# A change to a kernel

A Trainium2 kernel in Tile for eight cores. Each change is traced through the code before it is run; then its result is given, and at the end why.

## The inputs

From the reference program:

~~~python
kernel_name = 'mk_xattn_seq_d2_seqx_r4_6cfafa'
~~~

The reference program's inputs, by name, type and shape, before any split over the cores:

~~~text
x: bfloat16 [16, 256, 512]
ctx_2048: bfloat16 [16, 256, 512]
mask_1x1xSxS2_fc1: bfloat16 [1, 1, 256, 256]
mask_Bx1xSxS2_ff1: bfloat16 [16, 1, 256, 256]
L0_xattn_ln1_s: bfloat16 [512]
L0_xattn_ln1_b: bfloat16 [512]
L0_xattn_w_qkv: bfloat16 [512, 1536]
L0_xattn_b_qkv: bfloat16 [1536]
L0_xattn_w_ao: bfloat16 [512, 512]
L0_xattn_b_ao: bfloat16 [512]
L0_xattn_ln2_s: bfloat16 [512]
L0_xattn_ln2_b: bfloat16 [512]
L0_xattn_w_q: bfloat16 [512, 512]
L0_xattn_b_q: bfloat16 [512]
L0_xattn_w_kv: bfloat16 [512, 1024]
L0_xattn_b_kv: bfloat16 [1024]
L0_xattn_w_co: bfloat16 [512, 512]
L0_xattn_b_co: bfloat16 [512]
L0_xattn_ln3_s: bfloat16 [512]
L0_xattn_ln3_b: bfloat16 [512]
L0_xattn_w1: bfloat16 [512, 2048]
L0_xattn_b1: bfloat16 [2048]
L0_xattn_w2: bfloat16 [2048, 512]
L0_xattn_b2: bfloat16 [512]
L1_xattn_theta_w: bfloat16 [128, 256]
L1_xattn_theta_b: bfloat16 [128]
L1_xattn_phi_w: bfloat16 [128, 256]
L1_xattn_phi_b: bfloat16 [128]
L1_xattn_g_w: bfloat16 [128, 256]
L1_xattn_g_b: bfloat16 [128]
L1_xattn_w_w: bfloat16 [256, 128]
L1_xattn_w_b: bfloat16 [256]
L1_xattn_bn_gamma: bfloat16 [256]
L1_xattn_bn_beta: bfloat16 [256]
L1_xattn_bn_mean: bfloat16 [256]
L1_xattn_bn_var: bfloat16 [256]
~~~

## The kernel

This version passes the check below. Lines that stand in the diff are not repeated here, as marked.

~~~python
import concourse.bass as bass
import concourse.tile as tile
from concourse import mybir
from concourse.masks import make_identity
F32 = mybir.dt.float32
BF = mybir.dt.bfloat16
AF = mybir.ActivationFunctionType
OP = mybir.AluOpType
CORES = ("core_a", "core_b", "hbm")
EPS = 1e-5
SHIFT = 20.0
SCALE = 1.0 / (32.0 ** 0.5)
ROWS = [
    ("L0_xattn_ln1_s", 4), ("L0_xattn_ln1_b", 4), ("L0_xattn_b_qkv", 12),
    ("L0_xattn_ln2_s", 4), ("L0_xattn_ln2_b", 4), ("L0_xattn_b_q", 4), ("L0_xattn_b_kv", 8),
    ("L0_xattn_ln3_s", 4), ("L0_xattn_ln3_b", 4), ("L0_xattn_b1", 16),
    ("L1_xattn_theta_b", 1), ("L1_xattn_w_b", 2), ("L1_xattn_bn_gamma", 2),
    ("L1_xattn_bn_beta", 2), ("L1_xattn_bn_mean", 2), ("L1_xattn_bn_var", 2),
]
def input_shard_spec():
    return {
        "x": (CORES, None, None),
        "ctx_2048": (CORES, None, None),
        "mask_Bx1xSxS2_ff1": (CORES, None, None, None),
    }
def kernel(tc, ins, outs):
    nc = tc.nc
    out = outs[0]
    g = {k.replace("L0_xattn_", "").replace("L1_xattn_", "l1_"): v for k, v in ins.items()}
    with tc.sbuf_pool(name="const", bufs=1) as C, tc.sbuf_pool(name="big", bufs=1) as BIG, tc.sbuf_pool(name="work", bufs=2) as W, \
            tc.psum_pool(name="ps_sc", bufs=2) as PSC, tc.psum_pool(name="ps_cx", bufs=1) as PCX, tc.psum_pool(name="ps_dn", bufs=1) as PDN, \
# ... lines 32 to 137 stand in the diff
            ps = pj(BF, 1024)
            for kt in range(2):
                for qt in range(2):
# ... lines 141 to 147 stand in the diff
        q2T = C.tile([128, 4, 512], BF, name="q2T")
        k2T = C.tile([128, 4, 512], BF, name="k2T")
        v2 = C.tile([128, 4, 512], BF, name="v2")
        def projT(dst, m, w, c0, src, t0, n, bias, eng):
            ps = pj()
            for k in range(4):
                nc.tensor.matmul(ps[:, 0:n], lhsT=w[:, k, c0:c0 + 128], rhs=src[:, k, t0:t0 + n],
                                 start=(k == 0), stop=(k == 3))
            if eng == "act":
                nc.scalar.activation(dst[:, m, t0:t0 + n], ps[:, 0:n], AF.Identity, bias=bias)
            else:
                nc.vector.tensor_scalar(dst[:, m, t0:t0 + n], ps[:, 0:n], bias, None, op0=OP.add)
        def projN(dst, tt, w, c0, src, eng):
            ps = pj()
            for k in range(4):
                nc.tensor.matmul(ps[:], lhsT=src[:, k, tt * 128:(tt + 1) * 128], rhs=w[:, k, c0:c0 + 512],
                                 start=(k == 0), stop=(k == 3))
            if eng == "act":
# ... lines 166 to 176 stand in the diff
        onehot = C.tile([128, 4, 32], BF, name="onehot")
        nc.vector.memset(onehot[:], 0.0)
        nc.vector.memset(onehot[:, 0, :], 1.0)
        nc.vector.memset(onehot[:, 0, 1:4], 0.0)
        for j in range(1, 4):
            nc.vector.memset(onehot[:, j, j:j + 1], 1.0)
        sel = C.tile([128, 4, 128], BF, name="sel")
        for j in range(4):
# ... lines 185 to 247 stand in the diff
            nc.vector.tensor_tensor(out_bc[:], ps[:], bc[bname][:], op=OP.add)
        ctxT = C.tile([128, 4, 512], BF, name="ctxT")
        ctx2T = C.tile([128, 4, 512], BF, name="ctx2T")
        bao = C.tile([128, 512], BF, name="bao")
        bco = C.tile([128, 512], BF, name="bco")
        x1 = C.tile([128, 4, 512], BF, name="x1")
# ... lines 254 to 297 stand in the diff
            for f in range(16):
                ps = pj()
                for k in range(4):
# ... lines 301 to 306 stand in the diff
                for f in range(16):
                    nc.tensor.matmul(ps[:], lhsT=hT[:, f, tt * 128:(tt + 1) * 128], rhs=w2[:, f, :],
                                     start=(f == 0), stop=(f == 15))
                nc.vector.tensor_tensor(x1[:, tt, :], ps[:], x1[:, tt, :], op=OP.add)
        pgT = C.tile([128, 2, 256], BF, name="pgT")
        wwT = C.tile([128, 256], BF, name="wwT")
        bns = C.tile([128, 2], F32, name="bns")
        cst = C.tile([128, 2], F32, name="cst")
        thb = C.tile([128, 1], BF, name="thb")
        AT = C.tile([128, 2, 2, 256], BF, name="AT")
        ob = C.tile([128, 2, 2], F32, name="ob")
        def l1_weights():
            ps = pj(BF, 1024)
            for ct in range(2):
                for w in range(2):
# ... lines 322 to 337 stand in the diff
                nc.vector.tensor_scalar(wws[:, t, :], ww[:, t, :], bns[:, t:t + 1], None, op0=OP.mult)
            ps = pj(BF, 1024)
            for t in range(2):
# ... lines 341 to 348 stand in the diff
                    for ct in range(2):
                        nc.tensor.matmul(ps[:, mm * 256:(mm + 1) * 256],
                                         lhsT=c_sb[:, 2 * b + ct, m * 128:(m + 1) * 128], rhs=pgT[:, ct, :],
# ... lines 352 to 376 stand in the diff
            for t in range(2):
                ps = pj()
                for ct in range(2):
                    nc.tensor.matmul(ps[:], lhsT=AT[:, b, ct, t * 128:(t + 1) * 128], rhs=x1[:, 2 * b + ct, :],
                                     start=(ct == 0), stop=(ct == 1))
                nc.vector.scalar_tensor_tensor(y[:, t, :], ps[:], ob[:, b, t:t + 1], x1[:, 2 * b + t, :],
                                               op0=OP.add, op1=OP.add)
            with tc.collective(replica_groups=[list(range(8))], shared_outs=[every[b][:]], sems=1) as cc:
                (recv,) = cc.sems
                cc.remote_dma_broadcast_einops(every[b][:].rearrange("p r t n -> p r (t n)"),
                                               y[:].rearrange("p t n -> p (t n)"),
                                               remote_sem=recv, repeat="R p f -> S p R f")
                cc.wait_inc(recv, 16, acquire=[every[b][:]])
            ov = out.rearrange("(r b) (t p) n -> b r t p n", b=2, p=128)[b]
# ... lines 391 to 417 stand in the diff
~~~

## The check

Each version is built for the chip and then run in the instruction-level simulator with its race detector on. The run must end, and the outputs must be finite and agree with the reference within bounds. A version can fail by a data race, a semaphore race, a deadlock, NaN or inf, wrong values, a read of memory that it has not written, or a refusal by the build. The simulator fills memory that was never written with NaN and refuses most reads of bytes that still belong to an earlier tile. Tile gives a tile its slot at its first write; tiles of one tag take their slots in the order in which the code first writes them, while other ready work may be reordered; a deadlock over slots is found when the kernel is built.

## Change 1, to the kernel above

~~~diff
--- before.py
+++ after.py
@@ -32,106 +32,108 @@
             tc.psum_pool(name="ps_pj", bufs=2) as PPJ:
         def pj(dt=F32, w=512):
             return PPJ.tile([128, w], dt, name="pj", tag="pj")
+        nc.scalar.preload_act_table_set("natural_log_exp_and_others")
         x_sb = C.tile([128, 4, 512], BF, name="x_sb")
-        xv = ins["x"].rearrange("b (t p) h -> p (b t) h", p=128)
-        for t in range(4):
-            nc.sync.dma_start(out=x_sb[:, t, :], in_=xv[:, t, :])
-        rows = C.tile([128, 128], BF, name="rows")
-        nc.vector.memset(rows[:], 0.0)
+        xv = ins["x"].rearrange("b (t p) h -> p b t h", p=128)
+        for b in range(2):
+            nc.sync.dma_start(out=x_sb[:, 2 * b:2 * b + 2, :], in_=xv[:, b])
         rofs = {}
-        r = 0
-        for nm, n in ROWS:
-            rofs[nm.replace("L0_xattn_", "").replace("L1_xattn_", "l1_")] = r
-            nc.gpsimd.dma_start(out=rows[r:r + n, :], in_=ins[nm].rearrange("(j p) -> j p", p=128))
-            r += n
-        def wload(eng, nm, kt, n):
-            t = C.tile([128, kt, n], BF, name="w_" + nm)
-            eng.dma_start(out=t[:], in_=g[nm].rearrange("(k p) n -> p k n", p=128))
-            return t
+        rows = []
+        for gi_, names in enumerate((ROWS[:3], ROWS[3:])):
+            rt = C.tile([128, 128], BF, name=f"rows{gi_}")
+            nc.gpsimd.memset(rt[:], 0.0)
+            r = 0
+            for nm, n in names:
+                rofs[nm.replace("L0_xattn_", "").replace("L1_xattn_", "l1_")] = (gi_, r)
+                nc.scalar.dma_start(out=rt[r:r + n, :], in_=ins[nm].rearrange("(j p) -> j p", p=128))
+                r += n
+            rows.append(rt)
+        def kview(nm):
+            return g[nm].rearrange("(k p) n -> p k n", p=128)
         w_qkv = BIG.tile([128, 4, 1536], BF, name="w_qkv", tag="b0")
-        wq_v = g["w_qkv"].rearrange("(k p) n -> p k n", p=128)
         for c in range(3):
-            nc.sync.dma_start(out=w_qkv[:, :, c * 512:(c + 1) * 512], in_=wq_v[:, :, c * 512:(c + 1) * 512])
+            nc.sync.dma_start(out=w_qkv[:, :, c * 512:(c + 1) * 512], in_=kview("w_qkv")[:, :, c * 512:(c + 1) * 512])
         m1_nat = C.tile([128, 2, 256], BF, name="m1_nat")
-        nc.scalar.dma_start(out=m1_nat[:], in_=ins["mask_1x1xSxS2_fc1"].rearrange("a b (t p) k -> p (a b t) k", p=128))
+        nc.sync.dma_start(out=m1_nat[:], in_=ins["mask_1x1xSxS2_fc1"].rearrange("a b (t p) k -> p (a b t) k", p=128))
         c_sb = C.tile([128, 4, 512], BF, name="c_sb")
-        nc.scalar.dma_start(out=c_sb[:], in_=ins["ctx_2048"].rearrange("b (t p) h -> p (b t) h", p=128))
-        mB_nat = C.tile([128, 4, 256], BF, name="mB_nat")
-        nc.scalar.dma_start(out=mB_nat[:], in_=ins["mask_Bx1xSxS2_ff1"].rearrange("a b (t p) k -> p (a b t) k", p=128))
+        nc.sync.dma_start(out=c_sb[:], in_=ins["ctx_2048"].rearrange("b (t p) h -> p (b t) h", p=128))
         wA = BIG.tile([128, 4, 2048], BF, name="wA", tag="b1")
         w_kv, w_ao, w_q = wA[:, :, 0:1024], wA[:, :, 1024:1536], wA[:, :, 1536:2048]
-        nc.sync.dma_start(out=w_kv, in_=g["w_kv"].rearrange("(k p) n -> p k n", p=128))
-        nc.scalar.dma_start(out=w_ao, in_=g["w_ao"].rearrange("(k p) n -> p k n", p=128))
+        nc.sync.dma_start(out=w_kv, in_=kview("w_kv"))
+        nc.sync.dma_start(out=w_ao, in_=kview("w_ao"))
         bc = {}
         for nm, n in (("b_ao", 512), ("b_co", 512), ("b2", 512)):
             t = C.tile([128, n], BF, name="bc_" + nm)
-            nc.scalar.dma_start(out=t[:], in_=g[nm].rearrange("(a n) -> a n", a=1).broadcast_to([128, n]))
+            nc.sync.dma_start(out=t[:], in_=g[nm].rearrange("(a n) -> a n", a=1).broadcast_to([128, n]))
             bc[nm] = t
+        mB_nat = C.tile([128, 4, 256], BF, name="mB_nat")
+        nc.sync.dma_start(out=mB_nat[:], in_=ins["mask_Bx1xSxS2_ff1"].rearrange("a b (t p) k -> p (a b t) k", p=128))
+        nc.sync.dma_start(out=w_q, in_=kview("w_q"))
+        w_co = C.tile([128, 4, 512], BF, name="w_co")
+        nc.sync.dma_start(out=w_co[:], in_=kview("w_co"))
         bpg = C.tile([128, 256], BF, name="bpg")
-        nc.scalar.dma_start(out=bpg[:, 0:128], in_=g["l1_phi_b"].rearrange("(a n) -> a n", a=1).broadcast_to([128, 128]))
-        nc.scalar.dma_start(out=bpg[:, 128:256], in_=g["l1_g_b"].rearrange("(a n) -> a n", a=1).broadcast_to([128, 128]))
-        nc.sync.dma_start(out=w_q, in_=g["w_q"].rearrange("(k p) n -> p k n", p=128))
-        w_co = wload(nc.scalar, "w_co", 4, 512)
+        nc.sync.dma_start(out=bpg[:, 0:128], in_=g["l1_phi_b"].rearrange("(a n) -> a n", a=1).broadcast_to([128, 128]))
+        nc.sync.dma_start(out=bpg[:, 128:256], in_=g["l1_g_b"].rearrange("(a n) -> a n", a=1).broadcast_to([128, 128]))
         pgw = C.tile([128, 2, 256], BF, name="pgw")
-        nc.scalar.dma_start(out=pgw[:, 0, :], in_=g["l1_phi_w"][:, :])
-        nc.scalar.dma_start(out=pgw[:, 1, :], in_=g["l1_g_w"][:, :])
+        nc.sync.dma_start(out=pgw[:, 0, :], in_=g["l1_phi_w"][:, :])
+        nc.sync.dma_start(out=pgw[:, 1, :], in_=g["l1_g_w"][:, :])
         th_w = C.tile([128, 256], BF, name="th_w")
-        nc.scalar.dma_start(out=th_w[:], in_=g["l1_theta_w"][:, :])
+        nc.sync.dma_start(out=th_w[:], in_=g["l1_theta_w"][:, :])
         ww = C.tile([128, 2, 128], BF, name="ww")
-        nc.scalar.dma_start(out=ww[:], in_=g["l1_w_w"].rearrange("(t p) c -> p t c", p=128))
+        nc.sync.dma_start(out=ww[:], in_=g["l1_w_w"].rearrange("(t p) c -> p t c", p=128))
         w1 = C.tile([128, 4, 2048], BF, name="w1")
-        w1v = g["w1"].rearrange("(k p) n -> p k n", p=128)
         for c in range(2):
-            nc.sync.dma_start(out=w1[:, :, c * 1024:(c + 1) * 1024], in_=w1v[:, :, c * 1024:(c + 1) * 1024])
+            nc.sync.dma_start(out=w1[:, :, c * 1024:(c + 1) * 1024], in_=kview("w1")[:, :, c * 1024:(c + 1) * 1024])
         w2 = C.tile([128, 16, 512], BF, name="w2")
-        w2v = g["w2"].rearrange("(k p) n -> p k n", p=128)
         for c in range(2):
-            nc.sync.dma_start(out=w2[:, c * 8:(c + 1) * 8, :], in_=w2v[:, c * 8:(c + 1) * 8, :])
+            nc.sync.dma_start(out=w2[:, c * 8:(c + 1) * 8, :], in_=kview("w2")[:, c * 8:(c + 1) * 8, :])
         ident = C.tile([128, 128], BF, name="ident")
         make_identity(nc, ident[:])
         ones128 = C.tile([128, 128], BF, name="ones128")
         nc.vector.memset(ones128[:], 1.0)
         epsc = C.tile([128, 1], F32, name="epsc")
         nc.vector.memset(epsc[:], EPS)
-        vt = C.tile([128, 128], F32, name="vt")
-        ps = pj(BF, 1024)
-        nc.tensor.transpose(ps[:, 0:128], rows[:], ident[:])
-        nc.vector.tensor_copy(vt[:], ps[:, 0:128])
-        def vcol(nm, j=0):
-            o = rofs[nm] + j
-            return vt[:, o:o + 1]
-        def ln_norm(src, tiles, nm):
+        vts = [C.tile([128, 128], F32, name=f"vt{i}") for i in range(2)]
+        def load_vt(i):
+            ps = pj(BF, 1024)
+            nc.tensor.transpose(ps[:, 0:128], rows[i][:], ident[:])
+            nc.vector.tensor_copy(vts[i][:], ps[:, 0:128])
+        def vcol(nm, j=0, n=1):
+            gi, o = rofs[nm]
+            return vts[gi][:, o + j:o + j + n]
+        def ln_stats(src, tiles):
             n = len(tiles)
             st = W.tile([128, n, 6], F32, name="ln_st", tag="st")
             mv = W.tile([128, n, 2], F32, name="ln_mv", tag="mv")
             rs = W.tile([128, n, 1], F32, name="ln_rs", tag="rs")
-            xn = W.tile([128, n, 512], BF, name="ln_xn", tag="xn")
             for i, t in enumerate(tiles):
                 nc.vector.bn_stats(st[:, i, :], src[:, t, :])
                 nc.vector.bn_aggr(mv[:, i, :], st[:, i, :])
             nc.scalar.activation(rs[:], mv[:, :, 1:2], AF.Ln, bias=epsc[:, 0:1])
             nc.scalar.activation(rs[:], rs[:], AF.Exp, scale=-0.5)
+            return mv, rs
+        def ln_apply(src, tiles, mvrs):
+            mv, rs = mvrs
+            xn = W.tile([128, len(tiles), 512], BF, name="ln_xn", tag="xn")
             for i, t in enumerate(tiles):
                 nc.vector.tensor_scalar(xn[:, i, :], src[:, t, :], mv[:, i, 0:1], rs[:, i, :],
                                         op0=OP.subtract, op1=OP.mult)
             return xn
-        def ln_T(xn, n, dst, tok0, s_nm, b_nm):
-            w = n * 128
-            per = 1024 // w
-            for j0 in range(0, 4, per):
-                ps = pj(BF, 1024)
-                for jj in range(per):
-                    for i in range(n):
-                        o = jj * w + i * 128
-                        nc.tensor.transpose(ps[:, o:o + 128], xn[:, i, (j0 + jj) * 128:(j0 + jj + 1) * 128], ident[:])
-                for jj in range(per):
-                    j = j0 + jj
-                    nc.vector.tensor_scalar(dst[:, j, tok0:tok0 + w], ps[:, jj * w:(jj + 1) * w],
-                                            vcol(s_nm, j), vcol(b_nm, j), op0=OP.mult, op1=OP.add)
+        def ln_T(xn, dst, tok0, s_nm, b_nm):
+            ps = pj(BF, 1024)
+            for j in range(4):
+                for i in range(2):
+                    o = j * 256 + i * 128
+                    nc.tensor.transpose(ps[:, o:o + 128], xn[:, i, j * 128:(j + 1) * 128], ident[:])
+            for j in range(4):
+                nc.vector.tensor_scalar(dst[:, j, tok0:tok0 + 256], ps[:, j * 256:(j + 1) * 256],
+                                        vcol(s_nm, j), vcol(b_nm, j), op0=OP.mult, op1=OP.add)
         xT = W.tile([128, 4, 512], BF, name="xT", tag="xT")
+        sts = [ln_stats(x_sb, [2 * b, 2 * b + 1]) for b in range(2)]
+        xns = [ln_apply(x_sb, [2 * b, 2 * b + 1], sts[b]) for b in range(2)]
+        load_vt(0)
         for b in range(2):
-            xn1 = ln_norm(x_sb, [2 * b, 2 * b + 1], "1")
-            ln_T(xn1, 2, xT, b * 256, "ln1_s", "ln1_b")
+            ln_T(xns[b], xT, b * 256, "ln1_s", "ln1_b")
         mT_self = C.tile([128, 2, 256], BF, name="mT_self")
         mT_x = C.tile([128, 2, 2, 256], BF, name="mT_x")
         def mask_T(nat, t0, dst):
@@ -141,7 +143,6 @@
                     nc.tensor.transpose(ps[:, kt * 256 + qt * 128:kt * 256 + qt * 128 + 128],
                                         nat[:, t0 + qt, kt * 128:(kt + 1) * 128], ident[:])
             nc.vector.tensor_copy(dst, ps[:, 0:512].rearrange("p (k q) -> p k q", k=2))
-        mask_T(m1_nat, 0, mT_self[:])
         qT = C.tile([128, 4, 512], BF, name="qT")
         kT = C.tile([128, 4, 512], BF, name="kT")
         v = C.tile([128, 4, 512], BF, name="v")
@@ -166,11 +167,6 @@
                 nc.scalar.activation(dst[:, tt, :], ps[:], AF.Copy)
             else:
                 nc.vector.tensor_copy(dst[:, tt, :], ps[:])
-        for m in range(4):
-            projT(qT, m, w_qkv, m * 128, xT, 0, 512, vcol("b_qkv", m), "act")
-            projT(kT, m, w_qkv, 512 + m * 128, xT, 0, 512, vcol("b_qkv", 4 + m), "dve")
-        for tt in range(4):
-            projN(v, tt, w_qkv, 1024, xT, "act" if tt % 2 else "dve")
         chk = C.tile([128, 8], F32, name="chk")
         shift = C.tile([128, 1], F32, name="shift")
         nc.vector.memset(shift[:], -SHIFT)
@@ -185,63 +181,86 @@
             nc.vector.tensor_copy(sel[:, j, :].rearrange("p (h d) -> p h d", h=4),
                                   ident[:].rearrange("p (h d) -> p h d", h=4)[:, :, j:j + 1].broadcast_to([128, 4, 32]))
         cnt = {"u": 0, "g": 0}
-        def attn_hg(b, hg, q, k, vv, mT, num, den):
-            P = W.tile([128, 4, 2, 256], BF, name="P", tag="P", bufs=3)
-            for pr in range(2):
-                sc = PSC.tile([128, 2, 512], F32, name="sc", tag="sc")
-                for kt in range(2):
-                    for i in range(2):
-                        h0 = 32 * (2 * pr + i)
-                        nc.tensor.matmul(sc[:, i, kt * 256:(kt + 1) * 256],
-                                         lhsT=k[h0:h0 + 32, hg, b * 256 + kt * 128:b * 256 + kt * 128 + 128],
-                                         rhs=q[h0:h0 + 32, hg, b * 256:b * 256 + 256],
-                                         start=True, stop=True)
-                u = cnt["u"]
-                cnt["u"] += 1
-                Pv = P[:, 2 * pr:2 * pr + 2, :, :].rearrange("p h k q -> p h (k q)")
-                nc.scalar.activation(Pv, sc[:], AF.Exp, scale=SCALE, bias=shift[:, 0:1])
-                mb = mT.rearrange("p (o k) q -> p o (k q)", o=1).broadcast_to([128, 2, 512])
-                eng = nc.gpsimd if u % 4 == 3 else nc.vector
-                eng.tensor_tensor(Pv, Pv, mb, op=OP.mult)
-            cx = PCX.tile([128, 512], F32, name="cx", tag="cx")
-            for which in range(2):
-                for kt in range(2):
-                    for h in range(4):
-                        if which == 0:
-                            nc.tensor.matmul(cx[32 * h:32 * h + 32, 0:256],
-                                             lhsT=vv[:, b * 2 + kt, hg * 128 + h * 32:hg * 128 + h * 32 + 32],
-                                             rhs=P[:, h, kt, :], start=(kt == 0), stop=(kt == 1),
-                                             tile_position=(0, 32 * h))
-                        else:
-                            nc.tensor.matmul(den[32 * h:32 * h + 32, 0:256], lhsT=onehot[:, hg, :],
-                                             rhs=P[:, h, kt, :], start=(hg == 0 and kt == 0),
-                                             stop=(hg == 3 and kt == 1), tile_position=(0, 32 * h))
-            nc.scalar.activation(num[:, hg, :], cx[:, 0:256], AF.Copy)
+        pend = []
+        def flush():
+            todo, pend[:] = list(pend), []
+            for f in todo:
+                f()
         def attn(b, q, k, vv, mT, ctxT):
             num = W.tile([128, 4, 256], F32, name="num", tag="num")
             den = PDN.tile([128, 512], F32, name="den", tag="den")
+            def pv(hg, P):
+                cx = PCX.tile([128, 512], F32, name="cx", tag="cx")
+                for kt in range(2):
+                    for h in range(4):
+                        nc.tensor.matmul(cx[32 * h:32 * h + 32, 0:256],
+                                         lhsT=vv[:, b * 2 + kt, hg * 128 + h * 32:hg * 128 + h * 32 + 32],
+                                         rhs=P[:, h, kt, :], start=(kt == 0), stop=(kt == 1),
+                                         tile_position=(0, 32 * h))
+                for kt in range(2):
+                    for h in range(4):
+                        nc.tensor.matmul(den[32 * h:32 * h + 32, 0:256], lhsT=onehot[:, hg, :],
+                                         rhs=P[:, h, kt, :], start=(hg == 0 and kt == 0),
+                                         stop=(hg == 3 and kt == 1), tile_position=(0, 32 * h))
+                nc.scalar.activation(num[:, hg, :], cx[:, 0:256], AF.Copy)
+                if hg == 3:
+                    pend.append(fin1)
+            def fin1():
+                gi = cnt["g"]
+                cnt["g"] += 1
+                rc = W.tile([128, 256], F32, name="rc", tag="rc")
+                nc.vector.reciprocal(rc[:], den[:, 0:256])
+                rcb = W.tile([128, 256], BF, name="rcb", tag="rcb")
+                nc.scalar.activation(rcb[:], rc[:], AF.Copy, accum_out=chk[:, 2 * gi:2 * gi + 1])
+                junk = W.tile([128, 256], BF, name="junk", tag="junk")
+                nc.scalar.activation(junk[:], den[:, 0:256], AF.Copy, accum_out=chk[:, 2 * gi + 1:2 * gi + 2])
+                pend.append(lambda: fin2(rcb))
+            def fin2(rcb):
+                for h2 in range(2):
+                    ps = pj()
+                    for j in range(2):
+                        nc.tensor.matmul(ps[:, j * 256:(j + 1) * 256], lhsT=sel[:, 2 * h2 + j, :], rhs=rcb[:],
+                                         start=True, stop=True)
+                    nc.vector.tensor_tensor(ctxT[:, 2 * h2:2 * h2 + 2, b * 256:(b + 1) * 256],
+                                            ps[:].rearrange("p (j q) -> p j q", j=2), num[:, 2 * h2:2 * h2 + 2, :],
+                                            op=OP.mult)
             for hg in range(4):
-                attn_hg(b, hg, q, k, vv, mT, num, den)
-            gi = cnt["g"]
-            cnt["g"] += 1
-            rc = W.tile([128, 256], F32, name="rc", tag="rc")
-            nc.vector.reciprocal(rc[:], den[:, 0:256])
-            rcb = W.tile([128, 256], BF, name="rcb", tag="rcb")
-            nc.scalar.activation(rcb[:], rc[:], AF.Copy, accum_out=chk[:, 2 * gi:2 * gi + 1])
-            junk = W.tile([128, 256], BF, name="junk", tag="junk")
-            nc.scalar.activation(junk[:], den[:, 0:256], AF.Copy, accum_out=chk[:, 2 * gi + 1:2 * gi + 2])
-            for h2 in range(2):
-                ps = pj()
-                for j in range(2):
-                    nc.tensor.matmul(ps[:, j * 256:(j + 1) * 256], lhsT=sel[:, 2 * h2 + j, :], rhs=rcb[:],
-                                     start=True, stop=True)
-                nc.vector.tensor_tensor(ctxT[:, 2 * h2:2 * h2 + 2, b * 256:(b + 1) * 256],
-                                        ps[:].rearrange("p (j q) -> p j q", j=2), num[:, 2 * h2:2 * h2 + 2, :],
-                                        op=OP.mult)
+                P = W.tile([128, 4, 2, 256], BF, name="P", tag="P", bufs=3)
+                for pr in range(2):
+                    sc = PSC.tile([128, 2, 512], F32, name="sc", tag="sc")
+                    for kt in range(2):
+                        for i in range(2):
+                            h0 = 32 * (2 * pr + i)
+                            nc.tensor.matmul(sc[:, i, kt * 256:(kt + 1) * 256],
+                                             lhsT=k[h0:h0 + 32, hg, b * 256 + kt * 128:b * 256 + kt * 128 + 128],
+                                             rhs=q[h0:h0 + 32, hg, b * 256:b * 256 + 256],
+                                             start=True, stop=True)
+                    u = cnt["u"]
+                    cnt["u"] += 1
+                    Pv = P[:, 2 * pr:2 * pr + 2, :, :].rearrange("p h k q -> p h (k q)")
+                    nc.scalar.activation(Pv, sc[:], AF.Exp, scale=SCALE, bias=shift[:, 0:1])
+                    flush()
+                    yield
+                    mb = mT.rearrange("p (o k) q -> p o (k q)", o=1).broadcast_to([128, 2, 512])
+                    eng = nc.gpsimd if u % 4 == 2 else nc.vector
+                    eng.tensor_tensor(Pv, Pv, mb, op=OP.mult)
+                pend.append(lambda hg=hg, P=P: pv(hg, P))
+        def weave(main, fillers, per):
+            fillers = list(fillers)
+            i = 0
+            acc = 0.0
+            for _ in main:
+                acc += per
+                while i < len(fillers) and acc >= fillers[i][0] * 0.5:
+                    acc -= fillers[i][0]
+                    fillers[i][1]()
+                    i += 1
+            for f in fillers[i:]:
+                f[1]()
         def fold_bias(w, bname, voff, out_bc):
             br = W.tile([128, 4, 128], BF, name="br", tag="br")
             for k in range(4):
-                nc.vector.tensor_scalar(br[:, k, :], ones128[:], vcol(voff[0], voff[1] + k), None, op0=OP.mult)
+                nc.gpsimd.tensor_scalar(br[:, k, :], ones128[:], vcol(voff[0], voff[1] + k), None, op0=OP.mult)
             ps = pj()
             for k in range(4):
                 nc.tensor.matmul(ps[:], lhsT=br[:, k, :], rhs=w[:, k, :], start=(k == 0), stop=(k == 3))
@@ -254,44 +273,38 @@
         x1T = W.tile([128, 4, 512], BF, name="x1T", tag="xT")
         x2T = W.tile([128, 4, 512], BF, name="x2T", tag="xT")
         cT = C.tile([128, 4, 512], BF, name="cT")
-        def out_proj(src, w, res, dst, b):
-            for tt in (2 * b, 2 * b + 1):
-                ps = pj()
-                for k in range(4):
-                    nc.tensor.matmul(ps[:], lhsT=src[:, k, tt * 128:(tt + 1) * 128], rhs=w[:, k, :],
-                                     start=(k == 0), stop=(k == 3))
-                nc.vector.tensor_tensor(dst[:, tt, :], ps[:], res[:, tt, :], op=OP.add)
+        def out_proj_tt(src, w, res, dst, tt):
+            ps = pj()
+            for k in range(4):
+                nc.tensor.matmul(ps[:], lhsT=src[:, k, tt * 128:(tt + 1) * 128], rhs=w[:, k, :],
+                                 start=(k == 0), stop=(k == 3))
+            nc.vector.tensor_tensor(dst[:, tt, :], ps[:], res[:, tt, :], op=OP.add)
         def add_bias(dst, src, bcast, b):
             nc.gpsimd.tensor_tensor(dst[:, 2 * b:2 * b + 2, :], src[:, 2 * b:2 * b + 2, :],
                                     bcast[:].rearrange("p (o n) -> p o n", o=1).broadcast_to([128, 2, 512]), op=OP.add)
-        def self_attn(b):
-            attn(b, qT, kT, v, mT_self[:], ctxT)
-        def cross_q(b):
-            out_proj(ctxT, w_ao, x_sb, x1, b)
-            xn = ln_norm(x1, [2 * b, 2 * b + 1], "2")
-            add_bias(x1, x1, bco, b)
-            ln_T(xn, 2, x1T, b * 256, "ln2_s", "ln2_b")
-            for m in range(4):
-                projT(q2T, m, w_q, m * 128, x1T, b * 256, 256, vcol("b_q", m), "dve")
-        def cross_kv():
-            for j0 in range(0, 4, 2):
-                ps = pj(BF, 1024)
-                for jj in range(2):
-                    for t in range(4):
-                        nc.tensor.transpose(ps[:, jj * 512 + t * 128:jj * 512 + t * 128 + 128],
-                                            c_sb[:, t, (j0 + jj) * 128:(j0 + jj + 1) * 128], ident[:])
-                nc.vector.tensor_copy(cT[:, j0:j0 + 2, :], ps[:].rearrange("p (j t) -> p j t", j=2))
-            for m in range(4):
-                projT(k2T, m, w_kv, m * 128, cT, 0, 512, vcol("b_kv", m), "dve")
-            for tt in range(4):
-                projN(v2, tt, w_kv, 512, cT, "dve")
-        def cross_attn(b):
-            attn(b, q2T, k2T, v2, mT_x[:, b, :, :], ctx2T)
-        def mlp_in(b):
-            out_proj(ctx2T, w_co, x1, x1, b)
-            xn = ln_norm(x1, [2 * b, 2 * b + 1], "3")
-            add_bias(x1, x1, bc["b2"], b)
-            ln_T(xn, 2, x2T, b * 256, "ln3_s", "ln3_b")
+        def post_chain(b, src, w, res, dst, xT_, s_nm, b_nm, bcast):
+            st = {}
+            tl = [2 * b, 2 * b + 1]
+            def norm():
+                st["x"] = ln_apply(dst, tl, st["s"])
+                add_bias(dst, dst, bcast, b)
+            return [
+                (520, lambda: out_proj_tt(src, w, res, dst, tl[0])),
+                (520, lambda: out_proj_tt(src, w, res, dst, tl[1])),
+                (0, lambda: st.__setitem__("s", ln_stats(dst, tl))),
+                (0, norm),
+                (900, lambda: ln_T(st["x"], xT_, b * 256, s_nm, b_nm)),
+            ]
+        def proj_list(ms, *args):
+            return [(130 * 4 * args[5] // 256, lambda m=m: projT(args[0], m, args[1], args[2] + m * 128, args[3], args[4], args[5],
+                                                       vcol(args[6], args[7] + m), args[8])) for m in ms]
+        def cT_part(j0):
+            ps = pj(BF, 1024)
+            for jj in range(2):
+                for t in range(4):
+                    nc.tensor.transpose(ps[:, jj * 512 + t * 128:jj * 512 + t * 128 + 128],
+                                        c_sb[:, t, (j0 + jj) * 128:(j0 + jj + 1) * 128], ident[:])
+            nc.vector.tensor_copy(cT[:, j0:j0 + 2, :], ps[:].rearrange("p (j t) -> p j t", j=2))
         hT = C.tile([128, 16, 512], BF, name="hT")
         def mlp1(b):
             t0 = b * 256
@@ -301,6 +314,7 @@
                     nc.tensor.matmul(ps[:, 0:256], lhsT=w1[:, k, f * 128:(f + 1) * 128], rhs=x2T[:, k, t0:t0 + 256],
                                      start=(k == 0), stop=(k == 3))
                 nc.scalar.activation(hT[:, f, t0:t0 + 256], ps[:, 0:256], AF.Gelu_apprx_tanh, bias=vcol("b1", f))
+                yield
         def mlp2(b):
             for tt in (2 * b, 2 * b + 1):
                 ps = pj()
@@ -322,16 +336,12 @@
                     nc.tensor.transpose(ps[:, ct * 256 + w * 128:ct * 256 + w * 128 + 128],
                                         pgw[:, w, ct * 128:(ct + 1) * 128], ident[:])
             nc.vector.tensor_copy(pgT[:], ps[:, 0:512].rearrange("p (c o) -> p c o", c=2))
-            o = rofs["l1_bn_var"]
-            nc.scalar.activation(bns[:], vt[:, o:o + 2], AF.Ln, bias=epsc[:, 0:1])
+            nc.scalar.activation(bns[:], vcol("l1_bn_var", 0, 2), AF.Ln, bias=epsc[:, 0:1])
             nc.scalar.activation(bns[:], bns[:], AF.Exp, scale=-0.5)
-            o = rofs["l1_bn_gamma"]
-            nc.vector.tensor_tensor(bns[:], bns[:], vt[:, o:o + 2], op=OP.mult)
-            o, o2 = rofs["l1_w_b"], rofs["l1_bn_mean"]
-            nc.vector.tensor_tensor(cst[:], vt[:, o:o + 2], vt[:, o2:o2 + 2], op=OP.subtract)
+            nc.vector.tensor_tensor(bns[:], bns[:], vcol("l1_bn_gamma", 0, 2), op=OP.mult)
+            nc.vector.tensor_tensor(cst[:], vcol("l1_w_b", 0, 2), vcol("l1_bn_mean", 0, 2), op=OP.subtract)
             nc.vector.tensor_tensor(cst[:], cst[:], bns[:], op=OP.mult)
-            o = rofs["l1_bn_beta"]
-            nc.vector.tensor_tensor(cst[:], cst[:], vt[:, o:o + 2], op=OP.add)
+            nc.vector.tensor_tensor(cst[:], cst[:], vcol("l1_bn_beta", 0, 2), op=OP.add)
             nc.vector.tensor_copy(thb[:], vcol("l1_theta_b"))
             wws = C.tile([128, 2, 128], BF, name="wws")
             for t in range(2):
@@ -341,8 +351,11 @@
                 nc.tensor.transpose(ps[:, t * 128:(t + 1) * 128], wws[:, t, :], ident[:])
             nc.vector.tensor_copy(wwT[:], ps[:, 0:256])
         def l1_ctx(b):
-            pg = W.tile([128, 4, 256], BF, name="pg", tag="pg")
-            for m2 in range(2):
+            st = {}
+            def pgm(m2):
+                if m2 == 0:
+                    st["pg"] = W.tile([128, 4, 256], BF, name="pg", tag="pg")
+                pg = st["pg"]
                 ps = pj()
                 for mm in range(2):
                     m = m2 * 2 + mm
@@ -352,25 +365,31 @@
                                          start=(ct == 0), stop=(ct == 1))
                 nc.vector.tensor_tensor(pg[:, m2 * 2:m2 * 2 + 2, :], ps[:].rearrange("p (m o) -> p m o", m=2),
                                         bpg[:].rearrange("p (a o) -> p a o", a=1).broadcast_to([128, 2, 256]), op=OP.add)
-            ps = pj()
-            for m in range(4):
-                nc.tensor.matmul(ps[:, 0:128], lhsT=pg[:, m, 128:256], rhs=pg[:, m, 0:128],
-                                 start=(m == 0), stop=(m == 3))
-            MT = W.tile([128, 128], BF, name="MT", tag="MT")
-            nc.vector.tensor_scalar(MT[:], ps[:, 0:128], 1.0 / 512.0, None, op0=OP.mult)
-            ps = pj()
-            nc.tensor.matmul(ps[:, 0:256], lhsT=MT[:], rhs=wwT[:], start=True, stop=True)
-            U = W.tile([128, 256], BF, name="U", tag="U")
-            nc.vector.tensor_copy(U[:], ps[:, 0:256])
-            ps = pj()
-            for t in range(2):
-                nc.tensor.matmul(ps[:, t * 256:(t + 1) * 256], lhsT=th_w[:, t * 128:(t + 1) * 128], rhs=U[:],
-                                 start=True, stop=True)
-            nc.vector.tensor_copy(AT[:, b, :, :], ps[:].rearrange("p (t o) -> p t o", t=2))
-            ps = pj()
-            for t in range(2):
-                nc.tensor.matmul(ps[:, t:t + 1], lhsT=U[:, t * 128:(t + 1) * 128], rhs=thb[:], start=True, stop=True)
-            nc.vector.tensor_tensor(ob[:, b, :], ps[:, 0:2], cst[:], op=OP.add)
+            def mt():
+                pg = st["pg"]
+                ps = pj()
+                for m in range(4):
+                    nc.tensor.matmul(ps[:, 0:128], lhsT=pg[:, m, 128:256], rhs=pg[:, m, 0:128],
+                                     start=(m == 0), stop=(m == 3))
+                st["MT"] = W.tile([128, 128], BF, name="MT", tag="MT")
+                nc.vector.tensor_scalar(st["MT"][:], ps[:, 0:128], 1.0 / 512.0, None, op0=OP.mult)
+            def uu():
+                ps = pj()
+                nc.tensor.matmul(ps[:, 0:256], lhsT=st["MT"][:], rhs=wwT[:], start=True, stop=True)
+                st["U"] = W.tile([128, 256], BF, name="U", tag="U")
+                nc.vector.tensor_copy(st["U"][:], ps[:, 0:256])
+            def at():
+                U = st["U"]
+                ps = pj()
+                for t in range(2):
+                    nc.tensor.matmul(ps[:, t * 256:(t + 1) * 256], lhsT=th_w[:, t * 128:(t + 1) * 128], rhs=U[:],
+                                     start=True, stop=True)
+                nc.vector.tensor_copy(AT[:, b, :, :], ps[:].rearrange("p (t o) -> p t o", t=2))
+                ps = pj()
+                for t in range(2):
+                    nc.tensor.matmul(ps[:, t:t + 1], lhsT=U[:, t * 128:(t + 1) * 128], rhs=thb[:], start=True, stop=True)
+                nc.vector.tensor_tensor(ob[:, b, :], ps[:, 0:2], cst[:], op=OP.add)
+            return [(520, lambda: pgm(0)), (520, lambda: pgm(1)), (250, mt), (130, uu), (350, at)]
         every = [BIG.tile([128, 8, 2, 512], BF, name=f"every{b}", tag=f"b{b}") for b in range(2)]
         def final(b):
             y = W.tile([128, 2, 512], BF, name="y", tag="y")
@@ -391,27 +410,59 @@
             for rr in range(8):
                 eng = nc.sync if rr % 2 == 0 else nc.scalar
                 eng.dma_start(out=ov[rr].rearrange("t p n -> p t n"), in_=every[b][:, rr, :, :])
-        self_attn(0)
-        fold_bias(w_ao, "b_ao", ("b_qkv", 8), bao)
-        for b in range(2):
-            add_bias(x_sb, x_sb, bao, b)
-        for b in range(2):
-            mask_T(mB_nat, 2 * b, mT_x[:, b, :, :])
-        fold_bias(w_co, "b_co", ("b_kv", 4), bco)
-        cross_kv()
-        cross_q(0)
-        self_attn(1)
-        cross_attn(0)
-        cross_q(1)
-        l1_weights()
-        l1_ctx(0)
-        l1_ctx(1)
-        mlp_in(0)
-        cross_attn(1)
-        mlp1(0)
-        mlp2(0)
-        final(0)
-        mlp_in(1)
-        mlp1(1)
-        mlp2(1)
-        final(1)
+        def pT(dst, m, c0, bias, eng):
+            return (1040, lambda: projT(dst, m, w_qkv, c0 + m * 128, xT, 0, 512, bias, eng))
+        def pN(dst, tt, w, c0, src, eng):
+            return (1040, lambda: projN(dst, tt, w, c0, src, eng))
+        ET = mybir.EngineType
+        with tc.manual_schedule(engines={ET.PE, ET.Activation, ET.DVE, ET.Pool}):
+            qk = []
+            for m in range(4):
+                qk.append(pT(qT, m, 0, vcol("b_qkv", m), "act"))
+                qk.append(pT(kT, m, 512, vcol("b_qkv", 4 + m), "dve"))
+            vs = [pN(v, tt, w_qkv, 1024, xT, "act" if tt % 2 else "dve") for tt in range(4)]
+            for f in qk[:2]:
+                f[1]()
+            mask_T(m1_nat, 0, mT_self[:])
+            load_vt(1)
+            x1T = W.tile([128, 4, 512], BF, name="x1T", tag="xT")
+            kv = [(900, lambda: cT_part(0)), (900, lambda: cT_part(2))]
+            kv += [(1040, lambda m=m: projT(k2T, m, w_kv, m * 128, cT, 0, 512, vcol("b_kv", m), "act")) for m in range(4)]
+            kv += [pN(v2, tt, w_kv, 512, cT, "act" if tt % 2 else "dve") for tt in range(4)]
+            def xres(b):
+                add_bias(x_sb, x_sb, bao, b)
+            weave(attn(0, qT, kT, v, mT_self[:], ctxT), vs[:2] + qk[2:] + vs[2:], 1350.0)
+            chA = post_chain(0, ctxT, w_ao, x_sb, x1, x1T, "ln2_s", "ln2_b", bco)
+            q2A = [(520, lambda m=m: projT(q2T, m, w_q, m * 128, x1T, 0, 256, vcol("b_q", m), "act")) for m in range(4)]
+            F = [kv[0], (1040, lambda: fold_bias(w_ao, "b_ao", ("b_qkv", 8), bao)), (0, lambda: xres(0)), (0, lambda: xres(1)),
+                 kv[1], (1040, lambda: fold_bias(w_co, "b_co", ("b_kv", 4), bco)), kv[2], chA[0], chA[1], kv[3], chA[2], kv[4], chA[3], kv[5],
+                 chA[4], kv[6]] + q2A + kv[7:]
+            weave(attn(1, qT, kT, v, mT_self[:], ctxT), F, 1600.0)
+            for b in range(2):
+                mask_T(mB_nat, 2 * b, mT_x[:, b, :, :])
+            chB = post_chain(1, ctxT, w_ao, x_sb, x1, x1T, "ln2_s", "ln2_b", bco)
+            q2B = [(520, lambda m=m: projT(q2T, m, w_q, m * 128, x1T, 256, 256, vcol("b_q", m), "act")) for m in range(4)]
+            l0 = l1_ctx(0)
+            l1 = l1_ctx(1)
+            F = [(700, l1_weights), l0[0], l0[1], chB[0], chB[1], l0[2], chB[2], l0[3], chB[3], l0[4], chB[4]] + q2B
+            weave(attn(0, q2T, k2T, v2, mT_x[:, 0, :, :], ctx2T), F, 900.0)
+            x2T = W.tile([128, 4, 512], BF, name="x2T", tag="xT")
+            chA = post_chain(0, ctx2T, w_co, x1, x1, x2T, "ln3_s", "ln3_b", bc["b2"])
+            F = [l1[0], l1[1], l1[2], chA[0], chA[1], l1[3], chA[2], l1[4], chA[3], chA[4]]
+            weave(attn(1, q2T, k2T, v2, mT_x[:, 1, :, :], ctx2T), F, 700.0)
+            chB = post_chain(1, ctx2T, w_co, x1, x1, x2T, "ln3_s", "ln3_b", bc["b2"])
+            m1a = mlp1(0)
+            flush()
+            next(m1a)
+            flush()
+            next(m1a)
+            next(m1a)
+            flush()
+            F = [chB[0], (0, lambda: None), chB[1], (0, lambda: None), chB[2], chB[3], chB[4]]
+            weave(m1a, F, 260.0)
+            mlp2(0)
+            final(0)
+            for _ in mlp1(1):
+                pass
+            mlp2(1)
+            final(1)
~~~

### Trace

1. The hunks, in order.
 - Hunk 1 (setup): adds a table preload; x loads become two DMAs; `rows` splits into two 128-row tiles with `vts`; most loads move to `nc.sync`; LN is split into `ln_stats`, `ln_apply` and `ln_T`.
 - Hunks 2 and 3: remove `mask_T(m1_nat, ...)` and the straight-line q/k/v projection loops from their places.
 - Hunk 4: `attn` becomes a generator with a `pend` list and `flush()`; `weave` is added; `fold_bias` scaling moves to Pool. PSUM tags sc, cx, den and pj are involved.
 - Hunk 5: output projection and LN chains become lists of (cost, closure).
 - Hunks 6 to 9: `mlp1` yields per `f`; `l1_weights` reads through `vcol`; `l1_ctx` becomes a list of closures.
 - Hunk 10: the driver runs under `tc.manual_schedule(engines={ET.PE, ET.Activation, ET.DVE, ET.Pool})` and interleaves attention with filler lists.

2. Rows. `ROWS[:3]` holds ln1_s, ln1_b and b_qkv, 4+4+12 = 20 rows. The rest sums to 4+4+4+8+4+4+16+1+2+2+2+2+2 = 55 rows. Both fit in 128. `nc.gpsimd.memset(rt[:], 0.0)` fills the tile before the row DMAs, and Tile orders those overlapping writes. Is a column read before its `vts` copy? `load_vt(0)` precedes the first `ln_T`, and the first projections read `b_qkv` from group 0. `load_vt(1)` is traced before the first `weave`, hence before any group 1 read. Closed.

3. LN split. Both `xns` are live at once under tag `xn` in `W` with `bufs=2`, so two slots suffice. `ln_T` puts 4×256 bf16 values in one `[128, 1024]` tile, 2048 bytes, which is one bank. The Trainium skill's PSUM page gives 2 KiB per bank. Closed.

4. PSUM count. `sc` is 2×512 fp32, two banks, with two buffers: 4. `cx` is 1, `den` is 1, `pj` is 2. Total 8 of 8, as before. Closed.

5. Deferred attention work and the single `den` slot. At the end of one `attn`, `pend` holds `pv(3)`. In the next `attn`:
 - Score step 1 flushes `pv(3)`, which appends `fin1`.
 - Score step 2 flushes `fin1`, which reads `den` and appends `fin2`. After it `pv(0)` is appended.
 - Score step 3 flushes `fin2`, then `pv(0)`, the first write of the new `den`.

 The old `den` readers precede the new `den` writer, so no slot cycle arises there. P has three buffers and at most two are needed before the older `pv` is issued. Closed.

6. The lists in hunk 10. Does a projection reach the score matmul that reads it? Before the first weave only `for f in qk[:2]` runs, that is q for m=0 and k for m=0. The remaining order is `vs[:2] + qk[2:] + vs[2:]`, which is v0, v1, q1, k1, q2, k2, q3, k3, v2, v3. Each costs 1040, and `per` is 1350.0.

7. `weave` by hand. The rule is `acc >= fillers[i][0] * 0.5`, a threshold of 520, then `acc -= fillers[i][0]`.
 - Yield 1 (hg 0, pr 0): acc 1350. v0 is issued, acc 310. Stop, 310 < 520.
 - Yield 2 (hg 0, pr 1): acc 1660. v1 is issued, acc 620. q1 is issued, acc -420. Stop, so k1 has not been issued.
 - The generator resumes, multiplies the mask, appends `pv(0)`, enters hg 1 and issues the pr 0 scores before its next yield.
 - Those scores use `lhsT=k[h0:h0 + 32, hg, ...]` with hg=1, i.e. `kT[0:64, 1, 0:256]` over pr 0.
 - Yield 3 (after these matmuls): acc 930. Only now is k1 issued, acc -110.

8. Could another line have written `kT[:, 1, :]` first? `kT` is a fresh `C.tile` with no memset, and its only writer is `projT` through `dst[:, m, t0:t0 + n]`. The earlier `qk[1]` call wrote index m=0 alone. `flush()` in these steps runs only `pv` and the `fin` closures, none of which project. The removed loop that projected all four m values before attention has no substitute. So hg 1, pr 0 reads `kT` bytes that nothing has written.

9. Could Tile reorder the k1 write ahead of the read? The read is traced first, so the later write is a write-after-read and must follow it. `manual_schedule` also names PE and the evicting engines. No read-after-write dependency on k1 exists at that point, so no schedule supplies the value.

10. Further trips.
 - Yield 4: acc 1240, q2 issued, acc 200; k2 is not issued.
 - hg 2, pr 0 then reads `kT[0:64, 2, 0:256]` unwritten.
 - Yield 5: acc 1550, k2 issued, acc 510; q3 misses 520 by 10.
 - Yield 6: acc 1860, q3 and k3 issued, acc -220.

 Head group 3 is therefore complete in time. Two head groups are affected, each in its first pair.

11. Do the later weaves repeat this?
 - Second self-attention, 1600: yield 1 issues kv[0] and the first fold; yield 2 issues both `xres` and kv[1]; yield 3 issues the second fold and kv[2], acc -120. `chA[0]`, which reads `ctxT`, comes at yield 4, after `fin2` at step 3.
 - First cross-attention, 900: yield 1 issues `l1_weights` (acc 200), yield 2 issues l0[0] and l0[1] (acc 60), so `chB[0]` waits for yield 3, after `fin2`.
 - Second cross-attention, 700: by yield 2, l1[0] to l1[2] are out, acc 110; `chA[0]` waits for yield 3.

 All three orders hold, and `weave` drains its remaining fillers at the end of each.

12. The tail. Three `flush()` calls run `pv(3)`, `fin1` and `fin2` before `chB[0]` reads `ctx2T`. Closed. The Pool `tensor_scalar` in `fold_bias` has SBUF operands only, and the Trainium skill's GPSIMD limit concerns PSUM. Closed.

13. Weighing. The certain fault, on every schedule, is the score matmul of hg 1, pr 0 reading `kT[0:64, 1, 0:256]` before k1 is projected; hg 2 repeats it. The unwritten bytes are NaN-filled in the simulator, so a NaN through `Exp` is the consequence, but the read of unwritten memory is met first. No cycle or race precedes it. The forecast is a read of memory that was never written.

Verdict before the run: it reads memory that it has not written, or goes out of bounds (chance of passing: 4 in 100).

### Result

The version read memory that it had not written, or went out of bounds.

~~~text
concourse.bass_interp.WorkerFailure: Worker process crashed during simulation: 1 (exit code 1), 2 (exit code 1), 3 (exit code 1), 4 (exit code 1), 5 (exit code 1), 6 (exit code 1), 7 (exit code 1), 8 (exit code 1)
Worker 1 raised RuntimeError: Attempt to read data for sbuf tensor kT_245 (id: 41) accessed memory that's uninitialized
(The other workers' errors are in this exception's `raised`, and on stderr.)
~~~

## Trying a fix

Steps 7, 8 and 10 found this fault: the message's `kT_245`, reported uninitialized by worker 1, is the `kT` tile whose `k1` and `k2` projections trail their score matmuls. Projecting `qk[:4]` before the weave keeps `v0` and `v1` ahead of `pv(0)` too.

~~~diff
--- before.py
+++ after.py
@@ -422,5 +422,5 @@
                 qk.append(pT(kT, m, 512, vcol("b_qkv", 4 + m), "dve"))
             vs = [pN(v, tt, w_qkv, 1024, xT, "act" if tt % 2 else "dve") for tt in range(4)]
-            for f in qk[:2]:
+            for f in qk[:4]:
                 f[1]()
             mask_T(m1_nat, 0, mT_self[:])
@@ -432,5 +432,5 @@
             def xres(b):
                 add_bias(x_sb, x_sb, bao, b)
-            weave(attn(0, qT, kT, v, mT_self[:], ctxT), vs[:2] + qk[2:] + vs[2:], 1350.0)
+            weave(attn(0, qT, kT, v, mT_self[:], ctxT), vs[:2] + qk[4:] + vs[2:], 1350.0)
             chA = post_chain(0, ctxT, w_ao, x_sb, x1, x1T, "ln2_s", "ln2_b", bco)
             q2A = [(520, lambda m=m: projT(q2T, m, w_q, m * 128, x1T, 0, 256, vcol("b_q", m), "act")) for m in range(4)]
~~~

Yield 2 now issues `v1` and `q2`, yield 3 `k2`, before head group 2 starts after yield 4. `q3` follows at yield 4 and `k3` at yield 5, before group 3 after yield 6. `v0` and `v1` precede `pv(0)`. No tile or PSUM bank is added. The remaining risk is a second fault in the later weaves or the collective, which the early crash hid; their printed orders hold, so a pass is likely. Chance of passing: 86 in 100.

The patched version passed the check.

The run confirms that the unwritten read is gone in the simulator; the patched version was not run on a chip. The patch cures the fault: `k1` and `k2` now precede their scores. It gives up the overlap of `q1` and `k1` with attention and keeps the rest of the change. No run tested the `k2` part alone. `weave` still places `k2` and `k3` by budget, so another cost or `per` could bring the gap back.

## Why change 1 failed

The rule comes from the code and the check: a reader traced before its writer gets no value, and Tile takes the later write as one that must wait for the read. In the first passing kernel the loop `for m in range(4):` ran all of `projT(kT, m, ...)` before any attention.

On a chip, by the code (not run), those scores would be computed from bytes that k1 has not yet produced, so those heads would be wrong.

The trace in hindsight. The forecast was right. Steps 7 and 8 decided it, and they hold. The message bears out step 9, since the read was reached with nothing written. It names `kT` without an index, so index 1 rests on the arithmetic. The lateness of k2 for hg 2, named in step 10, was never run by itself; in the patched version k2 is issued at yield 3, before hg 2 begins. The orders in step 11 agree with the patched version's pass, which leaves those weaves as they were. No deciding step rests on left-out lines.

To carry over. When a change replaces projections run before attention with fillers issued by a cost budget, run the budget by hand and check that each filler, q, k or v, is traced before the first instruction that reads the slice it writes.
